# A change to a kernel

A Trainium2 kernel in raw Bass. Each change is traced through the code before it is run; then its result is given, and at the end why.

## The inputs

The reference program's inputs, by name, type and shape:

~~~text
L0_attn_hidden_states: float32 [4, 256, 512]
L0_attn_Wq: float32 [4096, 512]
L0_attn_bq: float32 [4096]
L0_attn_Wk: float32 [1024, 512]
L0_attn_bk: float32 [1024]
L0_attn_Wv: float32 [1024, 512]
L0_attn_bv: float32 [1024]
L0_attn_Wo: float32 [512, 4096]
L0_attn_M: float32 [8, 128, 128]
L0_attn_z: float32 [8, 128]
L0_ffn_W_base: float32 [512, 512]
L0_ffn_b_base: float32 [512]
L0_ffn_W_router: float32 [8, 512]
L0_ffn_A: float32 [8, 16, 512]
L0_ffn_B: float32 [8, 512, 16]
L1_attn_in_proj_w: float32 [18560, 512]
L1_attn_conv_w: float32 [10240, 1, 4]
L1_attn_conv_b: float32 [10240]
L1_attn_dt_bias: float32 [128]
L1_attn_A_log: float32 [128]
L1_attn_D: float32 [128]
L1_attn_norm_w: float32 [8192]
L1_attn_out_proj_w: float32 [512, 8192]
L1_ffn_W_up: float32 [512, 512]
L1_ffn_gate_w: float32 [4, 512]
L1_ffn_expert_bias: float32 [4]
L1_ffn_lora_A: float32 [4, 8, 512]
L1_ffn_lora_B: float32 [4, 512, 8]
~~~

## The kernel

This version passes the check below. Parts that the changes do not touch are left out, as marked.

~~~python
import concourse.bass as bass
import numpy as np
from concourse import mybir
from contextlib import ExitStack
F32 = mybir.dt.float32
F32R = mybir.dt.float32r
ALU = mybir.AluOpType
ACT = mybir.ActivationFunctionType
AX = mybir.AxisListType
P = 128
TOKENS, DIM = 1024, 512
NT = TOKENS // P
KT = DIM // P
HALF = 512
SEQS, CHUNKS = 4, 2
LN_EPS = 1e-5
AH, AG = 8, 4
DEN_EPS = 1e-6
SH, SP_, SG = 128, 64, 8
GH = SH // SG
UH = GH // 2
CT = UH * SP_ // P
INTER = SH * SP_
CONV_TILES = 2 + 2 * CT
PROJ_TILES = 2 + 4 * CT
TAPS = 4
PAR = CONV_TILES * (TAPS + 1) + 2 * 2 * CT
SSM_EPS = 1e-5
AW = 256
UNITS = SG * 2
UNIT = 2 * NT * UH + SEQS * UH
STEPS = 2 * NT
ORDER = [14, 10, 11, 15, 12, 13, 16, 17, 6, 0, 1, 7, 2, 3, 4, 5, 8, 9]
LEAD = 8
W_BUFS, WO_BUFS, ROW_BUFS = 3, CT, 4
def f(ap):
    return ap.bitcast(F32)
def taken(nc, sems, name):
    sems.append(nc.alloc_semaphore(name))
    return sems[-1]
def give_back(nc, sems):
    nc.clear_and_free_semaphores(list(sems))
    nc.all_engine_barrier()
    sems.clear()
def mixer_kernel(nc, x_in, wq, bq, wo, mt, z, ffn0, ffn1, w_in, w_dt, par, dt_bias, a_log, w_out, out):
    sems = []
    with ExitStack() as ctx:
        def sb(name, shape, dt=F32):
            return ctx.enter_context(nc.sbuf_tensor(name, shape, dt))
        x_saved = nc.dram_tensor("x_saved", (P, NT, DIM), F32, kind="Internal").ap()
        ncs_dram = nc.dram_tensor("ncs_rows", (NT, SH, P), F32, kind="Internal").ap()
        ecs_dram = nc.dram_tensor("ecs_rows", (SH, SEQS * P), F32, kind="Internal").ap()
        units_dram = nc.dram_tensor("units", (UNITS, P, UNIT), F32, kind="Internal").ap()
        bank = ctx.enter_context(nc.psum_tensor("bank", [P, 8, HALF], F32))
        ident = sb("ident", [P, P])
        xh = sb("xh", [P, KT, TOKENS], F32R)
        xl = sb("xl", [P, KT, TOKENS], F32R)
# ... lines 58 to 78 left out
class Norm:
    def __init__(self, nc, ctx, sems, tag, x, ident, bank, xn=None):
        self.x, self.ident, self.bank = x, ident, bank
        def sb(name, shape, dt=F32):
            return ctx.enter_context(nc.sbuf_tensor(f"{tag}_{name}", shape, dt))
        def sem(name):
            return taken(nc, sems, (f"{tag}_{name}"))
# ... lines 86 to 96 left out
    def statistics(self, nc, t):
        return nc.vector.bn_stats(self.stats[:, t, :], self.x[:, t, :])
def rsqrt_vector(nc, dve, link, small, sd_ready, waits=1):
    dve.wait_ge(sd_ready, waits)
    link(nc.vector.reciprocal(small[:, 2, :], small[:, 1, :]))
    link(nc.vector.tensor_tensor(small[:, 3, :], small[:, 2, :], small[:, 2, :], ALU.mult))
    link(nc.vector.tensor_tensor(small[:, 4, :], small[:, 3, :], small[:, 0, :], ALU.mult))
    link(nc.vector.tensor_scalar(small[:, 3, :], small[:, 4, :], -0.5, 1.5, ALU.mult, ALU.add))
    link(nc.vector.tensor_tensor(small[:, 5, :], small[:, 2, :], small[:, 3, :], ALU.mult))
def norm_vector(nc, dve, n, xh, xl, loaded=None):
    count = [0]
    def link(ins):
        count[0] += 1
        ins.then_inc(n.chain, 1)
        dve.wait_ge(n.chain, count[0])
# ... lines 112 to 117 left out
        last = nc.vector.bn_aggr(n.mv[:, t, :], n.stats[:, t, :])
# ... lines 119 to 123 left out
    def normalise(t):
        if t >= 2:
            dve.wait_ge(n.turned, t - 1)
        nc.vector.tensor_scalar(n.xn[:, t % 2, :], n.x[:, t, :], n.small[:, 5, t:t + 1], n.small[:, 4, t:t + 1],
                                ALU.mult, ALU.add).then_inc(n.xn_ready, 1)
    normalise(0)
    normalise(1)
    for t in range(NT):
# ... lines 132 to 135 left out
        nc.vector.tensor_tensor(xl[:, :, cols], n.bank[:, t % 2, :].rearrange("p (k c) -> p k c", k=KT),
                                f(xh[:, :, cols]), ALU.subtract).then_inc(n.lo_ready, 1)
def norm_scalar(nc, act, n, xh, between=None, after=None):
    act.wait_ge(n.var_ready, 1)
    nc.scalar.activation(n.small[:, 1, :], n.small[:, 0, :], ACT.Sqrt).then_inc(n.sd_ready, 1)
    if between:
        between()
    for t in range(NT):
        act.wait_ge(n.turned, t + 1)
        nc.scalar.activation(xh[:, :, t * P:(t + 1) * P], n.bank[:, t % 2, :].rearrange("p (k c) -> p k c", k=KT),
                             ACT.Copy).then_inc(n.hi_ready, 1)
        if after:
            after(t)
def norm_tensor(nc, pe, n, after=None):
    for t in range(NT):
        pe.wait_ge(n.xn_ready, t + 1)
        if t >= 2:
            pe.wait_ge(n.lo_ready, t - 1)
        for k in range(KT):
            last = nc.tensor.transpose(n.bank[:, t % 2, k * P:(k + 1) * P], n.xn[:, t % 2, k * P:(k + 1) * P],
                                       n.ident[:])
        last.then_inc(n.turned, 1)
        if after:
            after(t)
def three_pass(nc, out, ah, al, bh, bl, first, last):
    nc.tensor.matmul(out, ah, bh, start=first, stop=False)
    nc.tensor.matmul(out, ah, bl, start=False, stop=False)
    return nc.tensor.matmul(out, al, bh, start=False, stop=last)
def attention_block(nc, sems, x, xh, xl, ident, bank, x_in, wq, bq, wo, mt, z, next_weights, next_norm):
    with ExitStack() as ctx:
        def sb(name, shape, dt=F32):
            return ctx.enter_context(nc.sbuf_tensor("a_" + name, shape, dt))
        def sem(name):
            return taken(nc, sems, ("a_" + name))
# ... lines 170 to 211 left out
        with nc.Block() as block:
            @block.sync
            def _(sp):
                for t in range(NT):
                    sp.dma_start(x[:, t, :], x_in[t]).then_inc(x_loaded[t], 16)
                for h in range(2):
                    sp.dma_start(wq_raw[:, h, :, :], wq[h * AG]).then_inc(wq_loaded[h], 16)
                with nc.allow_non_contiguous_dma("first query head's bias of each group"):
                    sp.dma_start(bq_sb[:, :], bq[:, 0:AH * AG:AG]).then_inc(small_loaded, 16)
                sp.dma_start(z_sb[:, :], z).then_inc(small_loaded, 16)
                sp.dma_start(mt_sb[:, :, :], mt).then_inc(small_loaded, 16)
                for h in range(AH):
                    if h >= 2:
                        sp.wait_ge(wo_summed, h - 1)
                    sp.dma_start(wo_raw[:, h % 2, :, :], wo[h]).then_inc(wo_loaded[h % 2], 16)
                    if h + 2 < AH:
                        sp.wait_ge(wq_ready, h + 1)
                        sp.dma_start(wq_raw[:, h % 2, :, :], wq[(h + 2) * AG]).then_inc(wq_loaded[h % 2], 16)
                next_weights.load(sp)
            @block.gpsimd
            def _(pool):
                nc.gpsimd.memset(ident[:], 1.0).then_inc(zeroed, 1)
                pool.wait_ge(zeroed, 1)
                nc.gpsimd.affine_select(out=ident[:], in_=ident[:], compare_op=ALU.is_equal, fill=0.0, base=0,
                                        pattern=[[-1, P]], channel_multiplier=1).then_inc(ident_ready, 1)
                next_weights.pad(pool)
                count = [0]
                def wq_low(h):
                    pool.wait_ge(wq_hi, h + 1)
                    nc.gpsimd.tensor_tensor(wq_l[:, h % 2, :, :], wq_raw[:, h % 2, :, :], f(wq_h[:, h % 2, :, :]),
                                            ALU.subtract).then_inc(wq_ready, 1)
                def sum_wo(h):
                    pool.wait_ge(wo_loaded[h % 2], 16 * (h // 2 + 1))
                    if h >= 2:
                        pool.wait_ge(mo_done, h - 1)
                    r = wo_raw[:, h % 2, :, :]
                    nc.gpsimd.tensor_tensor(r[:, 0:2, :], r[:, 0:2, :], r[:, 2:4, :], ALU.add).then_inc(pool_chain, 1)
                    count[0] += 1
                    pool.wait_ge(pool_chain, count[0])
                    nc.gpsimd.tensor_tensor(wo_sum[:, h % 2, :], r[:, 0, :], r[:, 1, :],
                                            ALU.add).then_inc(wo_summed, 1)
                wq_low(0)
                wq_low(1)
                sum_wo(0)
                for i in range(1, AH + 1):
                    if 2 <= i + 1 < AH:
                        wq_low(i + 1)
                    h = i - 1
                    pool.wait_ge(sh_ready, h + 1)
                    nc.gpsimd.tensor_tensor(sl[:, h % 2, :], s[:, h % 2, :], f(sh[:, h % 2, :]),
                                            ALU.subtract).then_inc(sl_ready, 1)
                    if i < AH:
                        sum_wo(i)
                next_weights.low(pool)
            @block.scalar
            def _(act):
                def wq_high(h):
                    act.wait_ge(wq_loaded[h % 2], 16 * (h // 2 + 1))
                    nc.scalar.activation(wq_h[:, h % 2, :, :], wq_raw[:, h % 2, :, :], ACT.Copy).then_inc(wq_hi, 1)
                def first_weights():
                    wq_high(0)
                    wq_high(1)
                norm_scalar(nc, act, n, xh, first_weights)
                act.wait_ge(bias_ready, 1)
                for h in range(AH):
                    act.wait_ge(q_done, h + 1)
                    if h >= 1:
                        act.wait_ge(s_ready, h)
                    q = bank[:, 2 * (h % 2):2 * (h % 2) + 2, :].rearrange("p a c -> p (a c)")
                    nc.scalar.activation(expq[:], q, ACT.Relu, bias=bq_neg[:, h:h + 1],
                                         scale=-1.0).then_inc(act_chain, 1)
                    act.wait_ge(act_chain, h + 1)
                    nc.scalar.activation(expq[:], expq[:], ACT.Exp, scale=-1.0)
                    nc.scalar.activation(reluq[:], q, ACT.Relu, bias=bq_sb[:, h:h + 1]).then_inc(q_read, 1)
                    if h + 2 < AH:
                        wq_high(h + 2)
                    act.wait_ge(s_ready, h + 1)
                    if h >= 2:
                        act.wait_ge(out_done, (h - 1) * NT)
                    nc.scalar.activation(sh[:, h % 2, :], s[:, h % 2, :], ACT.Copy).then_inc(sh_ready, 1)
                    act.wait_ge(mo_done, h + 1)
                    nc.scalar.activation(mo_h[:, h % 2, :], bank[:, 4, :], ACT.Copy).then_inc(mo_hi, 1)
                next_weights.high(act)
            @block.vector
            def _(dve):
                count = [0]
                def link(ins):
                    count[0] += 1
                    ins.then_inc(chain, 1)
                    dve.wait_ge(chain, count[0])
                norm_vector(nc, dve, n, xh, xl, x_loaded)
                dve.wait_ge(small_loaded, 48)
                nc.vector.tensor_scalar(bq_neg[:], bq_sb[:], -1.0, None, ALU.mult).then_inc(bias_ready, 1)
                def form_s(h):
                    dve.wait_ge(q_read, h + 1)
                    if h >= 2:
                        dve.wait_ge(sl_ready, h - 1)
                        dve.wait_ge(den_done, h - 1)
                    nc.vector.tensor_tensor(s[:, h % 2, :], expq[:], reluq[:], ALU.add).then_inc(s_ready, 1)
                def add_out(h, t):
                    dve.wait_ge(out_done, h * NT + t + 1)
                    nc.vector.scalar_tensor_tensor(
                        out=x[:, t, :], in0=bank[:, 6 + t % 2, :], scalar=rden[:, h % 2, t:t + 1],
                        in1=x[:, t, :], op0=ALU.mult, op1=ALU.add).then_inc(added, 1)
                for i in range(1, AH + 2):
                    for t in range(NT):
                        if t == 2 and i <= AH:
                            form_s(i - 1)
                        if i >= 2:
                            add_out(i - 2, t)
                        if i == AH + 1 and t >= 1:
                            dve.wait_ge(added, (AH - 1) * NT + t)
                            next_norm.statistics(nc, t - 1)
                    if i <= AH:
                        h = i - 1
                        dve.wait_ge(mo_hi, h + 1)
                        nc.vector.tensor_tensor(mo_l[:, h % 2, :], bank[:, 4, :], f(mo_h[:, h % 2, :]),
                                                ALU.subtract).then_inc(mo_ready, 1)
                        dve.wait_ge(den_done, h + 1)
                        if h >= 2:
                            dve.wait_ge(added, (h - 1) * NT)
                        first = (h % 2) * NT
                        link(nc.vector.tensor_scalar(rden[:, h % 2, :], bank[:, 5, first:first + NT], DEN_EPS, None,
                                                     ALU.add))
                        link(nc.vector.reciprocal(rden[:, h % 2, :], rden[:, h % 2, :]))
                dve.wait_ge(added, AH * NT)
                next_norm.statistics(nc, NT - 1)
            @block.tensor
            def _(pe):
                pe.wait_ge(ident_ready, 1)
                norm_tensor(nc, pe, n)
                pe.wait_ge(n.lo_ready, NT)
                pe.wait_ge(small_loaded, 48)
                for i in range(AH + 2):
                    if i < AH:
                        pe.wait_ge(wq_ready, i + 1)
                        if i >= 2:
                            pe.wait_ge(q_read, i - 1)
                    if i >= 2:
                        pe.wait_ge(sl_ready, i - 1)
                        pe.wait_ge(mo_ready, i - 1)
                    for t in range(NT):
                        if i < AH:
                            hf, k = t // KT, t % KT
                            last = three_pass(nc, bank[:, 2 * (i % 2) + hf, :], wq_h[:, i % 2, k, :],
                                              wq_l[:, i % 2, k, :], xh[:, k, hf * HALF:(hf + 1) * HALF],
                                              xl[:, k, hf * HALF:(hf + 1) * HALF], k == 0, k == KT - 1)
                            if t == NT - 1:
                                last.then_inc(q_done, 1)
                        if i >= 2:
                            h = i - 2
                            if h * NT + t >= 2:
                                pe.wait_ge(added, h * NT + t - 1)
                            tok = slice(t * P, (t + 1) * P)
                            three_pass(nc, bank[:, 6 + t % 2, :], sh[:, h % 2, tok], sl[:, h % 2, tok],
                                       mo_h[:, h % 2, :], mo_l[:, h % 2, :], True, True).then_inc(out_done, 1)
                    if 1 <= i <= AH:
                        h = i - 1
                        pe.wait_ge(wo_summed, h + 1)
                        if h >= 1:
                            pe.wait_ge(mo_ready, h)
                        nc.tensor.matmul(bank[:, 4, :], mt_sb[:, h, :], wo_sum[:, h % 2, :],
                                         start=True, stop=True).then_inc(mo_done, 1)
                        pe.wait_ge(s_ready, h + 1)
                        for t in range(NT):
                            col = (h % 2) * NT + t
                            last = nc.tensor.matmul(bank[:, 5, col:col + 1], s[:, h % 2, t * P:(t + 1) * P],
                                                    z_sb[:, h:h + 1], start=True, stop=True)
                        last.then_inc(den_done, 1)
class ExpertWeights:
    def __init__(self, nc, ctx, sems, tag, w_base, w_a, w_router, w_b, bias, experts, rank):
        self.nc, self.sources = nc, (w_base, w_a, w_router, w_b, bias)
        self.experts, self.ER = experts, experts * rank
        def sb(name, shape, dt=F32):
            return ctx.enter_context(nc.sbuf_tensor(f"{tag}_{name}", shape, dt))
        self.base = [sb("wb_raw", [P, KT, DIM]), sb("wb_h", [P, KT, DIM], F32R), sb("wb_l", [P, KT, DIM], F32R)]
        self.a = [sb("wa_raw", [P, KT, AW]), sb("wa_h", [P, KT, AW], F32R), sb("wa_l", [P, KT, AW], F32R)]
        self.b = [sb("b_raw", [self.ER, DIM]), sb("b_h", [self.ER, DIM], F32R), sb("b_l", [self.ER, DIM], F32R)]
        self.bias = sb("bias", [P, bias.shape[-1]])
        self.pad_zeroed = taken(nc, sems, f"{tag}_pad_zeroed")
        self.loaded = taken(nc, sems, f"{tag}_w_loaded")
        self.w_hi = taken(nc, sems, f"{tag}_w_hi")
        self.w_lo = taken(nc, sems, f"{tag}_w_lo")
    def pad(self, pool):
        self.nc.gpsimd.memset(self.a[0][:], 0.0).then_inc(self.pad_zeroed, 1)
    def load(self, sp):
        w_base, w_a, w_router, w_b, bias = self.sources
        ER, raw = self.ER, self.a[0]
        sp.wait_ge(self.pad_zeroed, 1)
        sp.dma_start(raw[:, :, 0:ER], w_a).then_inc(self.loaded, 16)
        sp.dma_start(raw[:, :, ER:ER + self.experts], w_router).then_inc(self.loaded, 16)
        sp.dma_start(self.b[0][:], w_b).then_inc(self.loaded, 16)
        sp.dma_start(self.bias[:], bias.to_broadcast([P, bias.shape[-1]])).then_inc(self.loaded, 16)
        sp.dma_start(self.base[0][:], w_base).then_inc(self.loaded, 16)
    def high(self, act):
        act.wait_ge(self.loaded, 80)
        for raw, hi, _ in (self.a, self.b, self.base):
            self.nc.scalar.activation(hi[:], raw[:], ACT.Copy).then_inc(self.w_hi, 1)
    def low(self, pool):
        for i, (raw, hi, lo) in enumerate((self.a, self.b, self.base)):
            pool.wait_ge(self.w_hi, i + 1)
            self.nc.gpsimd.tensor_tensor(lo[:], raw[:], f(hi[:]), ALU.subtract).then_inc(self.w_lo, 1)
def experts_block(nc, sems, tag, x, xh, xl, ident, bank, w, n, *, experts, rank, top2, scaling, split_low=False,
                  next_norm=None, out=None):
    ER = experts * rank
    wa_h, wa_l, wb_h, wb_l, b_h, b_l, bias_sb = *w.a[1:], *w.base[1:], *w.b[1:], w.bias
    with ExitStack() as ctx:
        def sb(name, shape, dt=F32):
            return ctx.enter_context(nc.sbuf_tensor(f"{tag}_{name}", shape, dt))
        def sem(name):
            return taken(nc, sems, (f"{tag}_{name}"))
# ... lines 423 to 443 left out
        with nc.Block() as block:
            @block.sync
            def _(sp):
                if out is not None:
                    for t in range(NT):
                        sp.wait_ge(added, t + 1)
                        sp.dma_start(out[t], x[:, t, :]).then_inc(stored, 16)
                    sp.wait_ge(stored, 16 * NT)
            @block.gpsimd
            def _(pool):
                if split_low:
                    w.low(pool)
                for e in range(experts):
                    last = nc.gpsimd.memset(rank_of[:, e:e + 1], float(experts - e))
                last.then_inc(rank_ready, 1)
                if top2:
                    pool.wait_ge(n.xn_ready, NT)
                    nc.gpsimd.tensor_tensor(x[:], x[:], bias_sb[:].unsqueeze(1).to_broadcast([P, NT, DIM]),
                                            ALU.add).then_inc(biased, 1)
            @block.scalar
            def _(act):
                def read_a(t):
                    if t >= 0:
                        act.wait_ge(a_done, t + 1)
                        nc.scalar.activation(hl[:, t, :], bank[:, 2 + t % 2, 0:ER + experts],
                                             ACT.Copy).then_inc(a_read, 1)
                norm_scalar(nc, act, n, xh, after=lambda t: read_a(t - 2))
                read_a(NT - 2)
                read_a(NT - 1)
                if top2:
                    act.wait_ge(logits_ready, 1)
                    nc.scalar.activation(sel[:, 0, :, :], sel[:, 0, :, :], ACT.Exp).then_inc(probs_ready, 1)
                for hf in range(2):
                    act.wait_ge(hw_turned, hf + 1)
                    nc.scalar.activation(hwt_h[:, hf, :], bank[0:ER, hf, :], ACT.Copy).then_inc(hwt_hi, 1)
            @block.vector
            def _(dve):
                count = [0]
                def link(ins):
                    count[0] += 1
                    ins.then_inc(chain, 1)
                    dve.wait_ge(chain, count[0])
                def over(v):
                    return v.unsqueeze(2).to_broadcast([P, NT, experts])
                def first_best(p, top, onehot):
                    link(nc.vector.tensor_reduce(top, p, AX.X, ALU.max))
                    link(nc.vector.tensor_tensor(sel[:, 5, :, :], p, over(top), ALU.is_equal))
                    ranks = rank_of[:].unsqueeze(1).to_broadcast([P, NT, experts])
                    link(nc.vector.tensor_tensor(sel[:, 5, :, :], sel[:, 5, :, :], ranks, ALU.mult))
                    link(nc.vector.tensor_reduce(m[:, 7, :], sel[:, 5, :, :], AX.X, ALU.max))
                    link(nc.vector.tensor_tensor(onehot, ranks, over(m[:, 7, :]), ALU.is_equal))
# ... lines 495 to 535 left out
                for t in range(NT):
                    dve.wait_ge(out_done, t + 1)
                    nc.vector.tensor_tensor(x[:, t, :], x[:, t, :], bank[:, 4 + t % 4, :], ALU.add).then_inc(added, 1)
                    if next_norm:
                        dve.wait_ge(added, t + 1)
                        next_norm.statistics(nc, t)
            @block.tensor
            def _(pe):
                def base(t):
                    pe.wait_ge(w.w_lo, 3)
                    if t >= 4:
                        pe.wait_ge(added, t - 3)
                    tok = slice(t * P, (t + 1) * P)
                    for k in range(KT):
                        three_pass(nc, bank[:, 4 + t % 4, :], xh[:, k, tok], xl[:, k, tok],
                                   wb_h[:, k, :], wb_l[:, k, :], k == 0, False)
                def products(t):
                    pe.wait_ge(n.lo_ready, t + 1)
                    pe.wait_ge(w.w_lo, 2)
                    if t >= 2:
                        pe.wait_ge(a_read, t - 1)
                    tok = slice(t * P, (t + 1) * P)
                    for k in range(KT):
                        last = three_pass(nc, bank[:, 2 + t % 2, 0:AW], xh[:, k, tok], xl[:, k, tok],
                                          wa_h[:, k, :], wa_l[:, k, :], k == 0, k == KT - 1)
                    last.then_inc(a_done, 1)
                    if t < 2:
                        base(t)
                norm_tensor(nc, pe, n, after=lambda t: products(t - 1) if t >= 1 else None)
                products(NT - 1)
                base(2)
                base(3)
                for hf in range(2):
                    pe.wait_ge(hw_ready, (hf + 1) * NT // 2)
                    for q in range(NT // 2):
                        last = nc.tensor.transpose(bank[0:ER, hf, q * P:(q + 1) * P], hw[:, hf * NT // 2 + q, :],
                                                   ident[:])
                    last.then_inc(hw_turned, 1)
                for t in range(NT):
                    hf, cols = t // (NT // 2), slice(t % (NT // 2) * P, (t % (NT // 2) + 1) * P)
                    pe.wait_ge(hwt_ready, hf + 1)
                    three_pass(nc, bank[:, 4 + t % 4, :], hwt_h[:, hf, cols], hwt_l[:, hf, cols],
                               b_h[:], b_l[:], False, True).then_inc(out_done, 1)
                    if 4 <= t + 3 < NT:
                        base(t + 3)
def project_half(nc, bank, w_h, w_l, xh, xl, j, hf):
    cols = slice(hf * HALF, (hf + 1) * HALF)
    for k in range(KT):
        last = three_pass(nc, bank[:, 2 * (j % 2) + hf, :], w_h[:, j % 2, k, :], w_l[:, j % 2, k, :],
                          xh[:, k, cols], xl[:, k, cols], k == 0, k == KT - 1)
    return last
def ssm_block(nc, ctx, sems, n, x_saved, ident, bank, acc, ssum, xh, xl, xdt, w_bufs, w_in, w_dt, par, dt_bias, a_log, w_out,
              ncs_dram, ecs_dram, units_dram):
    def sb(name, shape, dt=F32):
        return ctx.enter_context(nc.sbuf_tensor("m_" + name, shape, dt))
    def sem(name):
        return taken(nc, sems, ("m_" + name))
    CW = UH * P
    XW = UH * SP_
    CONV_PAR = CONV_TILES * (TAPS + 1)
    par_all = sb("par_all", [P, SG, PAR])
    par_conv = sb("par_conv", [P, CONV_PAR])
    par_dn = sb("par_dn", [P, PAR - CONV_PAR])
    causal = sb("causal", [P, P])
    w_raw, w_h, w_l = w_bufs
    xc = sb("xc", [P, 2, CT, TOKENS])
    gate = sb("gate", [P, 2, CT, TOKENS])
    cb = sb("cb", [P, NT, P])
    cb_across = sb("cb_across", [P, SEQS, P])
    mt = sb("mt", [P, ROW_BUFS, UH, P])
    unit = sb("unit", [P, 2, UNIT])
    z_h = sb("z_h", [P, 2, CT, P], F32R)
    xdd = sb("xdd", [P, XW])
    e = sb("e", [P, 2, CT, P])
    y = sb("y", [P, CT, P])
    ysq = sb("ysq", [P, CT, P])
    sq_acc = sb("sq_acc", [P, NT, P])
    ones = sb("ones", [P, 1])
    zg = sb("zg", [P, CT, P])
    z_l = sb("z_l", [P, 2, CT, P], F32R)
    wo_raw = sb("wo_raw", [P, WO_BUFS, DIM])
    wo_h = sb("wo_h", [P, CT, DIM], F32R)
    wo_l = sb("wo_l", [P, CT, DIM], F32R)
    ncs_units = ncs_dram.rearrange("t (g u h) s -> g u t h s", g=SG, u=2)
    ecs_units = ecs_dram.rearrange("(g u c two) (b s) -> g u two c b s", g=SG, u=2, two=2, b=SEQS)
    unit_parts = units_dram.rearrange("(g u) p c -> g u p c", g=SG)
    b_cm, c_cm = gate[:, 0, 2, :], gate[:, 0, 3, :]
    positive, abs_exp, recip, square = (xc[:, 1, i, :] for i in range(CT))
    series, dt_cm, adt, ncs = (gate[:, 1, i, :] for i in range(CT))
    ecs, end, ones_row = y, zg, cb_across[:, 0, :]
    dt_raw = ysq[:].rearrange("p c l -> p (c l)")
    dt_h, dt_l = (buf[:, 0, :].rearrange("p (k h) -> p k h", k=KT) for buf in (wo_h, wo_l))
    packed = acc[:].rearrange("p t d -> p (t d)")[:, 0:UNITS * UNIT].rearrange("p (u c) -> p u c", u=UNITS)
    bias = sb("bias", [P, 1])
    alog = sb("alog", [P, 1])
    a_pos = sb("a_pos", [P, 1])
    neg_last = sb("neg_last", [P, SEQS])
    dt_loaded = sem("dt_loaded")
    bias_loaded = sem("bias_loaded")
    dt_hi = sem("dt_hi")
    dt_split = sem("dt_split")
    dt_mm = sem("dt_mm")
    ones_ready = sem("ones_ready")
    a_ready = sem("a_ready")
    abs_ready = sem("abs_ready")
    e_ready = sem("e_ready")
    positive_ready = sem("positive_ready")
    chain = sem("chain")
    dt_ready = sem("dt_ready")
    ncs_ready = sem("ncs_ready")
    exps_ready = sem("exps_ready")
    dt_turned = sem("dt_turned")
    rest_turned = sem("rest_turned")
# ... lines 649 to 694 left out
    z_ready = sem("z_ready")
# ... lines 696 to 701 left out
    TILES = PROJ_TILES
# ... lines 703 to 705 left out
    CONVS, GATES = len(conv_index), len(gate_index)
    LEAD_CONVS, LEAD_GATES = sum(is_conv[:LEAD]), LEAD - sum(is_conv[:LEAD])
    C_TILE = ORDER.index(1)
    PROJECTED = [[n] for n in range(10)] + [[10, 11], [12], [13, 14], [15], [16], [17]]
    EARLY = [[-1]] + [[n] for n in range(10)] + [[11], [12], [14], [15], [16]]
    LATE = [[]] * 10 + [[10], [], [13], [], [], []]
    X_LAST = {0: 15, 1: 5}
    def at(g, s):
        return g * STEPS + (s + 1 + STEPS)
    def pair(g, s):
        return g * (STEPS // 2) + (s // 2 + 1 + STEPS // 2)
    def tile_at(g, m):
        return g * TILES + (m + 1 + TILES)
    def conv_at(g, m):
        return g * CONVS + ((m // TILES) * CONVS + conv_index[m % TILES] + 1 + CONVS)
    def gate_at(g, m):
        return g * GATES + ((m // TILES) * GATES + gate_index[m % TILES] + 1 + GATES)
    def wo_at(g, half, k):
        return g * (2 * CT) + (half * CT + k + 1)
    def own(kind):
        return kind != "lead"
    def ahead(kind, s):
        return kind != "last" if s >= STEPS else kind != "lead"
    def behind(kind, s):
        return kind != "lead" and (s >= 0 or kind != "first")
    def has_tile(kind, m):
        return kind != "last" if m >= LEAD else kind != "lead"
    def place(m):
        j = ORDER[m % TILES]
        if j < 2:
            return gate[:, 0, 2 + j, :]
        half, j = (0, j - 2) if j < 2 + 2 * CT else (1, j - 2 - 2 * CT)
        return xc[:, half, j, :] if j < CT else gate[:, half, j - CT, :]
    def conv_par(m):
        j = ORDER[m % TILES]
        return (j if j < 2 + CT else j - CT) * (TAPS + 1)
    def both(m):
        return bank[:, 2 * (m % 2):2 * (m % 2) + 2, :]
    def spread(values):
        return values.unsqueeze(2).to_broadcast([P, UH, SP_])
    def run(step, prepare):
        for s in range(NT, STEPS):
            prepare(s)
            step(-1, s, "lead")
        for g in range(SG):
            kind = "first" if g == 0 else "last" if g == SG - 1 else "middle"
            for s in range(STEPS):
                step(g, s, kind)
    with nc.Block() as block:
        @block.sync
        def _(sp):
# ... lines 757 to 769 left out
            def load_tile(g, m):
                n = m % TILES
                src = w_in[g + (m // TILES + (1 if n >= LEAD else 0)), ORDER[n]]
                sp.dma_start(w_raw[:, m % W_BUFS, :, :], src).then_inc(w_loaded[m % W_BUFS], 16)
            def load_rows(g, s):
                g, s = g + s // STEPS, s % STEPS
                src = ncs_units[g, s // NT, s % NT].rearrange("h s -> (h s)")
                sp.dma_start(mt[:, s % ROW_BUFS, :, :].rearrange("p h s -> p (h s)"),
                             src.unsqueeze(0).to_broadcast([P, CW])).then_inc(rows_loaded[s % ROW_BUFS], 16)
            def load_e(g, s):
                g, s = g + s // STEPS, s % STEPS
                b, slot = s % NT // CHUNKS, s // 2 % 2
                for part in range(2):
                    sp.dma_start(e[part * SP_:(part + 1) * SP_, slot, :, :],
                                 ecs_units[g, s // NT, part, :, b].unsqueeze(0).to_broadcast([SP_, CT, P])
                                 ).then_inc(e_loaded[slot], 16)
            def load_unit(g, half):
                sp.dma_start(unit[:, half, :], unit_parts[g, half]).then_inc(unit_loaded[half], 16)
            def load_wo(g, half, k):
                sp.dma_start(wo_raw[:, k % WO_BUFS, :], w_out[g, half * CT + k]).then_inc(wo_loaded[k % WO_BUFS], 16)
# ... lines 790 to 801 left out
            def prepare(s):
                if s == 12:
                    sp.wait_ge(ncs_ready, 1)
                    sp.dma_start(ncs_dram.rearrange("t h s -> h t s"),
                                 ncs.rearrange("p (t s) -> p t s", t=NT)).then_inc(ncs_stored, 16)
                if s == 13:
                    sp.wait_ge(ncs_stored, 16)
# ... lines 809 to 840 left out
        @block.gpsimd
        def _(pool):
            nc.gpsimd.memset(ones[:], 1.0)
            nc.gpsimd.memset(causal[:], 1.0).then_inc(pool_built, 1)
            pool.wait_ge(pool_built, 1)
            nc.gpsimd.affine_select(out=causal[:], in_=causal[:], compare_op=ALU.is_ge, fill=0.0, base=0,
                                    pattern=[[1, P]], channel_multiplier=-1).then_inc(pool_built, 1)
            nc.gpsimd.memset(ones_row, 1.0).then_inc(ones_ready, 1)
            nc.gpsimd.memset(sq_acc[:], 0.0).then_inc(sq_zeroed, 1)
            pool.wait_ge(sq_zeroed, 1)
            pool.wait_ge(dt_hi, 1)
            nc.gpsimd.tensor_tensor(dt_l, dt_raw.rearrange("p (k h) -> p k h", k=KT), f(dt_h),
                                    ALU.subtract).then_inc(dt_split, 1)
            def prepare(s):
                if s == NT:
                    w_low(-1, LEAD)
                    w_low(-1, LEAD + 1)
                if s == STEPS - 1:
                    pool.wait_ge(units_stored, 16)
                    nc.gpsimd.memset(acc[:], 0.0).then_inc(acc_zeroed, 1)
            def w_low(g, m):
                pool.wait_ge(w_hi, tile_at(g, m))
                nc.gpsimd.tensor_tensor(w_l[:, m % 2, :, :], w_raw[:, m % W_BUFS, :, :],
                                        f(w_h[:, m % 2, :, :]), ALU.subtract).then_inc(w_split, 1)
            def to_chunk_end(g, s):
                g, s = g + s // STEPS, s % STEPS
                half, t = divmod(s, NT)
                pool.wait_ge(xdt_ready, at(g, s))
                pool.wait_ge(unit_loaded[half], (g + 1) * 16)
                pool.wait_ge(off_done, pair(g, s - 2))
                first = 2 * NT * UH + t // CHUNKS * UH
                nc.gpsimd.tensor_tensor(xdd[:].rearrange("p (h c) -> p h c", h=UH),
                                        xdt[:, s % 2, :].rearrange("p (h c) -> p h c", h=UH),
                                        spread(unit[:, half, first:first + UH]), ALU.mult).then_inc(xdd_ready, 1)
            def step(g, s, kind):
                t = s % NT
                for m in EARLY[s] + LATE[s]:
                    if has_tile(kind, m) and has_tile(kind, m + 2):
                        w_low(g, m + 2)
                if own(kind):
                    pool.wait_ge(zh_ready, at(g, s))
                    nc.gpsimd.tensor_tensor(z_l[:, s % 2, :, :], zg[:], f(z_h[:, s % 2, :, :]),
                                            ALU.subtract).then_inc(zl_ready, 1)
                    pool.wait_ge(sq_ready, at(g, s))
                    nc.gpsimd.tensor_tensor(ysq[:, 0:2, :], ysq[:, 0:2, :], ysq[:, 2:4, :],
                                            ALU.add).then_inc(sq_pair, 1)
                    pool.wait_ge(sq_pair, g * STEPS + (s + 1))
                    nc.gpsimd.tensor_tensor(sq_acc[:, t, :], sq_acc[:, t, :], ysq[:, 0, :],
                                            ALU.add).then_inc(sq_first, 1)
                    pool.wait_ge(sq_first, g * STEPS + (s + 1))
                    nc.gpsimd.tensor_tensor(sq_acc[:, t, :], sq_acc[:, t, :], ysq[:, 1, :],
                                            ALU.add).then_inc(sq_summed, 1)
                if s % 2 == 1 and ahead(kind, s + 1):
                    to_chunk_end(g, s + 1)
            run(step, prepare)
        @block.scalar
        def _(act):
            def w_high(g, m):
                act.wait_ge(w_loaded[m % W_BUFS], (g * (TILES // W_BUFS) + (m // W_BUFS + 5)) * 16)
                nc.scalar.activation(w_h[:, m % 2, :, :], w_raw[:, m % W_BUFS, :, :], ACT.Copy).then_inc(w_hi, 1)
            def evict(g, m):
                act.wait_ge(proj_done, tile_at(g, m))
# ... lines 903 to 905 left out
                if is_conv[n]:
                    act.wait_ge(conv_par_ready, g + (2 if n >= LEAD else 1))
                    act.wait_ge(z_ready if ORDER[n] < 2 else y_ready, at(g, free))
                    w = conv_par(m)
                    nc.scalar.activation(dst, src, ACT.Identity, bias=par_conv[:, w + TAPS:w + TAPS + 1],
                                         scale=par_conv[:, w + TAPS - 1:w + TAPS]).then_inc(first_tap, 1)
                else:
# ... lines 913 to 915 left out
                    else:
                        act.wait_ge(z_ready, at(g, free))
                    nc.scalar.activation(dst, src, ACT.Silu).then_inc(gate_done, 1)
            def silu(g, m):
                act.wait_ge(conv_done, conv_at(g, m))
                nc.scalar.activation(place(m), place(m), ACT.Silu).then_inc(silu_done, 1)
# ... lines 922 to 934 left out
            def wo_high(g, half, k):
                act.wait_ge(wo_loaded[k % WO_BUFS], (g * (2 * CT // WO_BUFS) + ((half * CT + k) // WO_BUFS + 1)) * 16)
                act.wait_ge(out_done, at(g, half * NT - 1))
                act.wait_ge(dn_par_ready, g + 1)
                nw = 2 * CT + half * CT + k
                nc.scalar.activation(wo_h[:, k, :], wo_raw[:, k % WO_BUFS, :], ACT.Identity,
                                     scale=par_dn[:, nw:nw + 1]).then_inc(wo_hi, 1)
            def weights_high(t):
                if t == 1:
                    act.wait_ge(dt_loaded, 16)
                    nc.scalar.activation(dt_h, dt_raw.rearrange("p (k h) -> p k h", k=KT), ACT.Copy).then_inc(dt_hi, 1)
                if t in (3, 5):
                    w_high(-1, LEAD + t // 4)
            norm_scalar(nc, act, n, xh, after=weights_high)
            def prepare(s):
                if s == NT:
# ... lines 951 to 953 left out
                    pre = bank[:, 4:6, :].rearrange("p a c -> p (a c)")
                    nc.scalar.activation(abs_exp, pre, ACT.Abs, bias=bias[:, 0:1]).then_inc(abs_ready, 1)
                    act.wait_ge(abs_ready, 1)
                    nc.scalar.activation(abs_exp, abs_exp, ACT.Exp, scale=-1.0).then_inc(e_ready, 1)
                    nc.scalar.activation(positive, pre, ACT.Relu, bias=bias[:, 0:1]).then_inc(positive_ready, 1)
                if s == 13:
                    act.wait_ge(ncs_ready, 1)
# ... lines 961 to 965 left out
            def step(g, s, kind):
# ... lines 967 to 977 left out
                if s == STEPS - 1 and kind != "last":
                    act.wait_ge(cb_across_done, g + 2)
                    act.wait_ge(off_done, pair(g, s))
                    nc.scalar.activation(cb_across[:], bank[:, 6, :].rearrange("p (b s) -> p b s", b=SEQS),
                                         ACT.Copy).then_inc(cb_across_ready, 1)
                for m in EARLY[s]:
                    if has_tile(kind, m) and is_conv[m % TILES]:
                        silu(g, m)
                for m in LATE[s]:
                    if has_tile(kind, m):
                        evict(g, m)
                        w_high(g, m + 2)
                if own(kind):
                    act.wait_ge(y_ready, at(g, s))
                    act.wait_ge(sq_summed, at(g, s - 1))
                    nc.scalar.activation(ysq[:], y[:], ACT.Square).then_inc(sq_ready, 1)
                    act.wait_ge(z_ready, at(g, s))
                    act.wait_ge(out_done, at(g, s - 2))
                    nc.scalar.activation(z_h[:, s % 2, :, :], zg[:], ACT.Copy).then_inc(zh_ready, 1)
                for m in LATE[s]:
                    if has_tile(kind, m):
                        silu(g, m)
            run(step, prepare)
        @block.vector
        def _(dve):
            count = [0]
            def link(ins):
                count[0] += 1
                ins.then_inc(chain, 1)
                dve.wait_ge(chain, count[0])
            def term(k):
                link(nc.vector.scalar_tensor_tensor(out=series, in0=series, scalar=1.0 / (2 * k + 1), in1=square,
                                                    op0=ALU.add, op1=ALU.mult))
            norm_vector(nc, dve, n, xh, xl)
            def prepare(s):
                if s == NT:
                    dve.wait_ge(par_loaded, 16)
                    dve.wait_ge(pool_built, 2)
                    dve.wait_ge(e_ready, 1)
                    link(nc.vector.tensor_scalar(recip, abs_exp, 2.0, None, ALU.add))
                    link(nc.vector.reciprocal(recip, recip))
                    link(nc.vector.tensor_tensor(abs_exp, abs_exp, recip, ALU.mult))
                    link(nc.vector.tensor_tensor(square, abs_exp, abs_exp, ALU.mult))
# ... lines 1021 to 1070 left out
            def add_out(g, s):
                dve.wait_ge(out_done, at(g, s))
                dve.wait_ge(acc_zeroed, 1)
                nc.vector.tensor_tensor(acc[:, s % NT, :], acc[:, s % NT, :], bank[:, 7, :],
                                        ALU.add).then_inc(acc_added, 1)
            def times_dt(g, s):
                g, s = g + s // STEPS, s % STEPS
                half, t = divmod(s, NT)
                dve.wait_ge(unit_loaded[half], (g + 1) * 16)
                dve.wait_ge(x_turned, at(g, s))
                dve.wait_ge(diag_done, at(g, s - 2))
                if s % 2 == 0:
                    dve.wait_ge(xdd_ready, pair(g, s - 2))
                nc.vector.tensor_tensor(xdt[:, s % 2, :].rearrange("p (h c) -> p h c", h=UH),
                                        bank[:, 6, :].rearrange("p (h c) -> p h c", h=UH),
                                        spread(unit[:, half, t * UH:(t + 1) * UH]), ALU.mult).then_inc(xdt_ready, 1)
            def wo_low(g, half, k):
                dve.wait_ge(wo_hi, wo_at(g, half, k))
                nw = 2 * CT + half * CT + k
                nc.vector.scalar_tensor_tensor(out=wo_l[:, k, :], in0=wo_raw[:, k % WO_BUFS, :],
                                               scalar=par_dn[:, nw:nw + 1], in1=f(wo_h[:, k, :]),
                                               op0=ALU.mult, op1=ALU.subtract).then_inc(wo_split, 1)
            def cb_evict(part):
                nc.vector.tensor_tensor(cb[:, part * CT:(part + 1) * CT, :],
                                        bank[:, 5, :].rearrange("p (b c) -> p b c", c=P),
                                        causal[:].unsqueeze(1).to_broadcast([P, CT, P]),
                                        ALU.mult).then_inc(cb_ready, 1)
            def mask(g, s):
                g, s = g + s // STEPS, s % STEPS
                dve.wait_ge(decay_ready, at(g, s))
                dve.wait_ge(cb_ready, g * 2 + (1 if s < CT else 2))
                slot = mt[:, s % ROW_BUFS, :, :]
                nc.vector.tensor_tensor(slot, slot, cb[:, s % NT, :].unsqueeze(1).to_broadcast([P, UH, P]),
                                        ALU.mult).then_inc(mt_ready, 1)
            def step(g, s, kind):
# ... lines 1106 to 1130 left out
                if own(kind):
# ... lines 1132 to 1139 left out
                    dve.wait_ge(sq_ready, at(g, s - 1))
                    dve.wait_ge(z_ready, at(g, s - 1))
                    for ct in range(CT):
                        d = half * CT + ct
# ... lines 1144 to 1156 left out
                    nc.vector.tensor_tensor(zg[:], y[:], gate[:, half, :, t * P:(t + 1) * P],
                                            ALU.mult).then_inc(z_ready, 1)
                if ahead(kind, s + 2):
                    mask(g, s + 2)
# ... lines 1161 to 1171 left out
        def _(pe):
            def project(g, m, hf):
                if hf == 0:
                    pe.wait_ge(w_split, tile_at(g, m))
                    before = m - 2
                    if is_conv[before % TILES]:
                        pe.wait_ge(conv_done, conv_at(g, before))
                    else:
                        pe.wait_ge(gate_done, gate_at(g, before))
                last = project_half(nc, bank, w_h, w_l, xh, xl, m, hf)
                if hf == 1:
                    last.then_inc(proj_done, 1)
            def turn(g, s):
                g, s = g + s // STEPS, s % STEPS
                half, t = divmod(s, NT)
                if t == 0:
                    pe.wait_ge(silu_done, conv_at(g - 1 + half, X_LAST[half]))
                pe.wait_ge(xdt_ready, at(g, s - 1))
                for ct in range(CT):
                    last = nc.tensor.transpose(bank[:, 6, ct * P:(ct + 1) * P], xc[:, half, ct, t * P:(t + 1) * P],
                                               ident[:])
                last.then_inc(x_turned, 1)
            def diag(g, s):
                pe.wait_ge(mt_ready, at(g, s))
                pe.wait_ge(xdt_ready, at(g, s))
                pe.wait_ge(y_ready, at(g, s - 1))
                for h in range(UH):
                    row = (h % 2) * SP_
                    last = nc.tensor.matmul(bank[row:row + SP_, 4, (h // 2) * P:(h // 2 + 1) * P],
                                            xdt[:, s % 2, h * SP_:(h + 1) * SP_], mt[:, s % ROW_BUFS, h, :],
                                            start=True, stop=True)
                last.then_inc(diag_done, 1)
            def across(g, s):
                pe.wait_ge(cb_across_ready, g + 1)
                pe.wait_ge(xdd_ready, pair(g, s))
                pe.wait_ge(off_ready, pair(g, s - 2))
                for ct in range(CT):
                    last = nc.tensor.matmul(bank[:, 5, ct * P:(ct + 1) * P], xdd[:, ct * P:(ct + 1) * P],
                                            cb_across[:, s % NT // CHUNKS, :], start=True, stop=True)
                last.then_inc(off_done, 1)
            def add_up(g, s):
                pe.wait_ge(zl_ready, at(g, s))
                pe.wait_ge(acc_added, at(g, s - 1))
                half, t = divmod(s, NT)
                if t == 0:
                    pe.wait_ge(wo_split, wo_at(g, half, CT - 1))
                for ct in range(CT):
                    last = three_pass(nc, bank[:, 7, :], z_h[:, s % 2, ct, :], z_l[:, s % 2, ct, :],
                                      wo_h[:, ct, :], wo_l[:, ct, :], ct == 0, ct == CT - 1)
                last.then_inc(out_done, 1)
            def dt_half(hf):
                cols = slice(hf * HALF, (hf + 1) * HALF)
                for k in range(KT):
                    last = three_pass(nc, bank[:, 4 + hf, :], dt_h[:, k, :], dt_l[:, k, :], xh[:, k, cols], xl[:, k, cols],
                                      k == 0, k == KT - 1)
                return last
            def first_half_of_dt(t):
                if t == 5:
                    pe.wait_ge(dt_split, 1)
                    pe.wait_ge(n.lo_ready, NT // 2)
                    dt_half(0)
# ... lines 1233 to 1254 left out
            def within(part):
                for i in range(CT):
                    cols = slice((part * CT + i) * P, (part * CT + i + 1) * P)
                    last = nc.tensor.matmul(bank[:, 5, i * P:(i + 1) * P], b_cm[:, cols], c_cm[:, cols],
                                            start=True, stop=True)
                return last
            def step(g, s, kind):
# ... lines 1262 to 1290 left out
                if s != STEPS - 1:
                    for m in todo[1:]:
                        project(g, m, 0)
                        project(g, m, 1)
                if s == STEPS - 2 and kind != "last":
                    pe.wait_ge(cb_ready, g * 2 + 3)
                    within(1).then_inc(cb_last_done, 1)
                    pe.wait_ge(xdt_ready, at(g, s + 1))
                    for b in range(SEQS):
                        first = b * CHUNKS * P
                        last = nc.tensor.matmul(bank[:, 6, b * P:(b + 1) * P], b_cm[:, first:first + P],
                                                c_cm[:, first + P:first + 2 * P], start=True, stop=True)
                    last.then_inc(cb_across_done, 1)
            run(step, prepare)
            add_up(SG - 1, STEPS - 1)
            pe.wait_ge(sq_summed, at(SG - 1, STEPS - 1))
            for t in range(NT):
                last = nc.tensor.matmul(bank[:, 3, t:t + 1], sq_acc[:, t, :], ones[:], start=True, stop=True)
            last.then_inc(ssum_done, 1)
def combine_block(nc, sems, x, x_saved, acc, ssum, next_weights, next_norm):
    with ExitStack() as ctx:
        small = ctx.enter_context(nc.sbuf_tensor("c_small", [P, 6, NT], F32))
        x_loaded = [taken(nc, sems, f"c_x_loaded{t}") for t in range(NT)]
        var_ready = taken(nc, sems, ("c_var_ready"))
        sd_ready = taken(nc, sems, ("c_sd_ready"))
        chain = taken(nc, sems, ("c_chain"))
        with nc.Block() as block:
            @block.sync
            def _(sp):
                for t in range(NT):
                    sp.dma_start(x[:, t, :], x_saved[:, t, :]).then_inc(x_loaded[t], 16)
                next_weights.load(sp)
            @block.gpsimd
            def _(pool):
                next_weights.pad(pool)
            @block.scalar
            def _(act):
                act.wait_ge(var_ready, 1)
                nc.scalar.activation(small[:, 1, :], small[:, 0, :], ACT.Sqrt).then_inc(sd_ready, 1)
                next_weights.high(act)
            @block.vector
            def _(dve):
                count = [0]
                def link(ins):
                    count[0] += 1
                    ins.then_inc(chain, 1)
                    dve.wait_ge(chain, count[0])
                nc.vector.tensor_scalar(small[:, 0, :], ssum[:], 1.0 / INTER, SSM_EPS, ALU.mult,
                                        ALU.add).then_inc(var_ready, 1)
                rsqrt_vector(nc, dve, link, small, sd_ready)
                for t in range(NT):
                    dve.wait_ge(x_loaded[t], 16)
                    link(nc.vector.scalar_tensor_tensor(out=x[:, t, :], in0=acc[:, t, :], scalar=small[:, 5, t:t + 1],
                                                        in1=x[:, t, :], op0=ALU.mult, op1=ALU.add))
                    next_norm.statistics(nc, t)
def _by_contraction(w):
    return np.ascontiguousarray(w.T.reshape(-1, P, w.shape[0]).transpose(1, 0, 2))
def _experts(w_base, a, router, b, bias):
    e, r, d = a.shape
    return [_by_contraction(w_base), _by_contraction(a.reshape(e * r, d)), _by_contraction(router),
            np.ascontiguousarray(b.transpose(0, 2, 1).reshape(e * r, -1)), bias.reshape(1, -1)]
# ... lines 1352 to 1381 left out
def kernel(**inputs):
    import concourse.bacc as _bacc
    from concourse.bass_utils import run_bass_kernel_spmd as _run
    arrays = _layout({k: np.asarray(v) for k, v in inputs.items()})
    nc = _bacc.Bacc("TRN2", target_bir_lowering=False, num_devices=1)
    t = {k: nc.dram_tensor(k, v.shape, F32, kind="ExternalInput").ap() for k, v in arrays.items()}
    out = nc.dram_tensor("out", (NT, P, DIM), F32, kind="ExternalOutput").ap()
    ffn = [[t[f"{tag}_{n}"] for n in ("base", "a", "router", "b", "bias")] for tag in ("f0", "f1")]
    mixer_kernel(nc, t["x_in"], t["wq_in"], t["bq_in"], t["wo_in"], t["mt_in"], t["z_in"], ffn[0], ffn[1],
                 t["w_in"], t["w_dt_in"], t["par_in"], t["dt_bias_in"], t["a_log_in"], t["w_out_in"], out)
    r = _run(nc, [arrays], core_ids=[0])
    return r.results[0]["out"].reshape(SEQS, TOKENS // SEQS, DIM)
~~~

## The check

Each version is built for the chip and then run in the instruction-level simulator with its race detector on. The run must end, and the outputs must be finite and agree with the reference within bounds. A version can fail by a data race, a semaphore race, a deadlock, NaN or inf, wrong values, a read of memory that it has not written, or a refusal by the build. The simulator fills memory that was never written with NaN and refuses most reads of bytes that still belong to an earlier tile.

## Change 1, to the kernel above

~~~diff
--- before.py
+++ after.py
@@ -599,7 +599,6 @@
     causal = sb("causal", [P, P])
     w_raw, w_h, w_l = w_bufs
     xc = sb("xc", [P, 2, CT, TOKENS])
-    gate = sb("gate", [P, 2, CT, TOKENS])
     cb = sb("cb", [P, NT, P])
     cb_across = sb("cb_across", [P, SEQS, P])
     mt = sb("mt", [P, ROW_BUFS, UH, P])
@@ -619,9 +618,6 @@
     ncs_units = ncs_dram.rearrange("t (g u h) s -> g u t h s", g=SG, u=2)
     ecs_units = ecs_dram.rearrange("(g u c two) (b s) -> g u two c b s", g=SG, u=2, two=2, b=SEQS)
     unit_parts = units_dram.rearrange("(g u) p c -> g u p c", g=SG)
-    b_cm, c_cm = gate[:, 0, 2, :], gate[:, 0, 3, :]
-    positive, abs_exp, recip, square = (xc[:, 1, i, :] for i in range(CT))
-    series, dt_cm, adt, ncs = (gate[:, 1, i, :] for i in range(CT))
     ecs, end, ones_row = y, zg, cb_across[:, 0, :]
     dt_raw = ysq[:].rearrange("p c l -> p (c l)")
     dt_h, dt_l = (buf[:, 0, :].rearrange("p (k h) -> p k h", k=KT) for buf in (wo_h, wo_l))
@@ -630,6 +626,14 @@
     alog = sb("alog", [P, 1])
     a_pos = sb("a_pos", [P, 1])
     neg_last = sb("neg_last", [P, SEQS])
+    with ExitStack() as early:
+        gate = early.enter_context(nc.sbuf_tensor("m_gate", [P, 2, CT, TOKENS], F32))
+    b_cm, c_cm = gate[:, 0, 2, :], gate[:, 0, 3, :]
+    positive, abs_exp, recip, square = (xc[:, 1, i, :] for i in range(CT))
+    series, dt_cm, adt, ncs = (gate[:, 1, i, :] for i in range(CT))
+    alias = sb("alias", [P, KT, DIM], F32R)
+    fil = sb("alias_f", [P, KT, DIM], F32)
+    alias_ready = sem("alias_ready")
     dt_loaded = sem("dt_loaded")
     bias_loaded = sem("bias_loaded")
     dt_hi = sem("dt_hi")
@@ -998,6 +1002,8 @@
                     if has_tile(kind, m):
                         silu(g, m)
             run(step, prepare)
+            act.wait_ge(z_ready, at(SG - 1, STEPS - 1))
+            nc.scalar.activation(alias[:], ysq[:].unsqueeze(1).to_broadcast([P, 4, 4, P]).rearrange("p a b c -> p a (b c)"), ACT.Copy).then_inc(alias_ready, 1)
         @block.vector
         def _(dve):
             count = [0]
@@ -1303,6 +1309,8 @@
                     last.then_inc(cb_across_done, 1)
             run(step, prepare)
             add_up(SG - 1, STEPS - 1)
+            pe.wait_ge(alias_ready, 1)
+            nc.tensor.matmul(bank[:, 2, :], alias[:, 0, 0:P], alias[:, 1, :], start=True, stop=True)
             pe.wait_ge(sq_summed, at(SG - 1, STEPS - 1))
             for t in range(NT):
                 last = nc.tensor.matmul(bank[:, 3, t:t + 1], sq_acc[:, t, :], ones[:], start=True, stop=True)
~~~

### Trace

1. Hunks in order.
 - Hunk 1 drops `gate` from its old place in the allocation order.
 - Hunk 2 drops the three view lines over `gate` and `xc`.
 - Hunk 3 allocates `gate` in `with ExitStack() as early:`, which closes at once. It then rebuilds the views and adds `alias` [P,4,512] F32R, `fil` [P,4,512] F32 and semaphore `alias_ready`.
 - Hunk 4 adds, after ScalarE's `run`, a wait on `z_ready` and an ACTIVATE that reads `ysq` and writes `alias`.
 - Hunk 5 adds, on TensorE after the last `add_up`, a wait on `alias_ready` and a matmul into bank 2.

2. Space. `gate` takes 2*4*1024*4 = 32768 bytes per partition, and its range is released before `alias` (8192) and `fil` (8192) are taken. If they reuse that range, growth is nil. `alias` then lies over `gate[:, 0, 0:2, :]` and `fil` over `gate[:, 0, 2:4, :]`. `fil` is never written or read.

3. Does the `alias` write hit `gate` bytes still in use? Half 0 of `gate` feeds `nc.vector.tensor_tensor(zg[:], y[:], gate[:, half, ...])` for s = 0..7. The write follows `act.wait_ge(z_ready, at(SG - 1, STEPS - 1))`: at(7,15) = 7*16+32 = 144, the last VectorE product. For g = 7 `kind` is "last", so `has_tile` admits only m < 8. ORDER[0:8] = 14,10,11,15,12,13,16,17, all of half 1. The printed PE reads of `b_cm`/`c_cm` in `step` are guarded by `kind != "last"`. The wait on 144 therefore covers the product reads, and no late tile writes half 0.

4. Operands. `ysq` [P,4,128] becomes [P,1,4,128], is broadcast to [P,4,4,128], then merged to [P,4,512]. This matches `alias[:]`, which is written whole. The matmul takes a 128-column stationary operand and a 512-column moving one, both F32R, giving 512 fp32 values, one bank. `alias` is written by an ACT.Copy before `alias_ready`, so the matmul meets no unwritten bytes.

5. Bank 2. Odd tiles use banks 2 and 3; the last is m = 7, j = 17, a gate tile evicted by ScalarE. The final z product needs that tile, so its eviction is complete before 144. Conv tile m = 5 was released before `project` of m = 7 by `pe.wait_ge(conv_done, ...)`. Bank 2 is free, and the result is read by no printed line.

6. Semaphores. `alias_ready` rises once to 1 and is awaited once at 1. ScalarE's added wait repeats the 144 already met in the last step. VectorE's product does not depend on `alias_ready`, so there is no cycle.

7. Who else touches `ysq` near the new read? ScalarE's last step, s = 15:
 - waits `sq_summed` at(7,14) = 143;
 - Square writes `ysq`, raising `sq_ready` to 144;
 - waits `z_ready` 144 and `out_done` 142;
 - copies `zg` to `z_h`, raising `zh_ready` to 144;
 - then the new ACTIVATE reads all of `ysq`.
 GpSimd for the same step waits `zh_ready` 144, forms `z_l`, waits `sq_ready` 144, then runs `nc.gpsimd.tensor_tensor(ysq[:, 0:2, :], ysq[:, 0:2, :], ysq[:, 2:4, :], ALU.add)`.

8. Is that GpSimd write ordered against the new read? Write before read would need ScalarE to wait for something that covers that add, such as `sq_pair`, or `sq_summed` at 144; its last such wait is 143, for the preceding step. Read before write would need GpSimd to wait for `alias_ready`; only PE does. Its `zh_ready` wait is met by the copy in front of the new ACTIVATE, not by the ACTIVATE itself. `z_ready` comes from VectorE, whose printed waits on this path are `sq_ready` and `z_ready` of s-1. Neither direction is closed. In earlier steps `act.wait_ge(sq_summed, at(g, s - 1))` protected Square; the added read has no counterpart.

9. Does ScalarE's own Square reach the read? No printed wait on `sq_ready` stands between them. The Trainium skill's VectorE page reports same-engine reads going stale without a semaphore, ScalarE's accumulator output used as the next `scale` included. This is a weaker second suspicion, since the `z_h` copy stands between.

10. The final `sq_acc` matmuls still follow `sq_summed` 144 and write bank 3; the added matmul on bank 2 is on the same PE queue and in another bank.

11. Weighing. The `gate`/`alias` overlap is held by the wait on 144, and shapes, bank and counts close. The access left open is the ScalarE read of `ysq[:, 0:2, :]` beside GpSimd's in-place add in the last step. It is unordered on every schedule, whatever the timing. The matmul's result is unused, so values would probably stay right, and the race detector is expected to report first.

Verdict before the run: it fails with a data race (chance of passing: 6 in 100).

### Result

The version failed with a data race.

~~~text
RaceCondition: Single-core race (core 0)
READ(m_ysq) without proper synchronization with prior op WRITE(m_ysq) which is Activation instruction #1946, but this READ is only synchronized with Activation instructions through #1945.
Prior Instruction I-8024 : ACT Activation wait:S[m_sq_summed]>=143 out=[dt.float32@m_ysq_set:[[512, 128], [1, 512]]] in=[dt.float32@m_y_set:[[512, 128], [1, 512]], 0, 1, 0] func=ActivationFunctionType.Square  update:S[m_sq_ready]++1
Current Instruction I-8029 : ACT Activation wait:S[m_z_ready]>=144 out=[dt.float32r@m_alias_set:[[2048, 128], [1, 2048]]] in=[dt.float32@m_ysq_set:[[512, 128], [0, 4], [1, 512]], 0, 1, 0] func=ActivationFunctionType.Copy  update:S[m_alias_ready]++1
~~~

## Trying a fix

Step 9 found it: I-8029 reads `m_ysq` written by Square I-8024 (#1946), while its synchronization reaches only #1945. Step 8's GpSimd race remains too. Waiting for `sq_summed` 144 closes both, because GpSimd first waits for `sq_ready` 144 and then finishes with `ysq`.

~~~diff
--- before.py
+++ after.py
@@ -1004,4 +1004,5 @@
             run(step, prepare)
             act.wait_ge(z_ready, at(SG - 1, STEPS - 1))
+            act.wait_ge(sq_summed, at(SG - 1, STEPS - 1))
             nc.scalar.activation(alias[:], ysq[:].unsqueeze(1).to_broadcast([P, 4, 4, P]).rearrange("p a b c -> p a (b c)"), ACT.Copy).then_inc(alias_ready, 1)
         @block.vector
~~~

The last `sq_summed` increment follows Square, the in-place add and both reads of `ysq`. GpSimd never waits for `alias_ready`, and its `zh_ready` 144 comes from the copy before the new wait, so there is no cycle. Space and counts stay unchanged. The remaining risk is a hidden race over the reused `gate` bytes or bank 2; the retained `z_ready` 144 likely covers it. Chance of passing: 90 in 100.

The patched version passed the check.

The pass confirms that the added wait orders the new read after the Square and GpSimd's in-place add; the patched version was not run on a chip. It cures both races and keeps the change whole. It also orders the ACTIVATE behind GpSimd's two adds into `sq_acc`, which only read `ysq`: `sq_pair` at 128 would do, since GpSimd's own waits on it count `g * STEPS + (s + 1)`, without the offset of 16 in `at`. That overlap is given up. No run tested a hunk alone.

## Why change 1 failed

The rule, from the message, is that issue order on one engine does not order a read after a write. The VectorE page of the Trainium skill says likewise that AWS's compiler treats a same-engine read-after-write as needing a semaphore. Before the change the printed reader of these squares was GpSimd, behind `pool.wait_ge(sq_ready, at(g, s))`.

Step 8's pair has its own rule: a read beside another engine's write needs a wait in one direction. Before the change no printed line of ScalarE's `step` read `ysq`, and `act.wait_ge(sq_summed, at(g, s - 1))` kept its next Square behind GpSimd's add.

On a chip the Square's pair is unsettled: the page finds one intervening VectorE op enough, and here the `z_h` ACTIVATE intervenes on ScalarE (not run). GpSimd's unordered add could change `alias`, but only the added matmul reads `alias`, and no printed line reads its bank 2 result, so the output is likely unharmed.

The trace in hindsight. The forecast of a data race was right, but it was decided in step 8 by a pair that the message does not name. The reported pair is step 9's.
Step 9 is false in "a weaker second suspicion": the Square against the new read is the reported fault.
Step 11 is false in "The access left open is the ScalarE read of `ysq[:, 0:2, :]` beside GpSimd's in-place add": the Square pair was open too, over all of `ysq`, and was reported first.
Step 8's own race follows from the code, though no run reported it. The patched version closes both pairs with one wait, so its pass does not tell them apart. Step 8 leaned on VectorE waits partly left out. The space reuse in step 2 stays unsettled.

To carry over. When a read is added on an engine that itself wrote the buffer before, look for a wait or an explicit drain that really covers that write and not just the one before it, such as a wait on that write's own semaphore value or on another engine's semaphore.
